# A change to a kernel

A Trainium2 kernel in raw Bass. Each change is traced through the code before it is run; then its result is given, and at the end why.

## The inputs

The reference program's inputs, by name, type and shape:

~~~text
x: float32 [4, 512, 256]
ctx_1024: float32 [4, 1024, 256]
mask_BxSxS2_bf1: bool [4, 512, 1024]
L0_xattn_w_sim: float32 [768]
L0_xattn_b_sim: float32 [1]
L0_xattn_W_qv: float32 [1024, 256]
L0_xattn_b_qv: float32 [256]
L0_ffn_gate_w: float32 [12, 256]
L0_ffn_expert_bias: float32 [12]
L0_ffn_w1: float32 [8, 512, 256]
L0_ffn_w2: float32 [8, 256, 512]
L1_xattn_Wq: float32 [256, 256]
L1_xattn_Wkv: float32 [256, 512]
L1_xattn_Wo: float32 [256, 256]
L1_ffn_Wg: float32 [256, 8]
L1_ffn_alpha: float32 [8]
L1_ffn_ln_w: float32 [8, 256]
L1_ffn_ln_b: float32 [8, 256]
L1_ffn_fc1_w: float32 [8, 256, 1024]
L1_ffn_fc1_b: float32 [8, 1024]
L1_ffn_fc2_w: float32 [8, 1024, 256]
L1_ffn_fc2_b: float32 [8, 256]
~~~

## The kernel

This version passes the check below. Parts that the changes do not touch are left out, as marked.

~~~python
from contextlib import ExitStack
import numpy as np
import concourse.bass as bass
from concourse import mybir
F32 = mybir.dt.float32
BF16 = mybir.dt.bfloat16
F32R = mybir.dt.float32r
I32 = mybir.dt.int32
U8 = mybir.dt.uint8
ALU = mybir.AluOpType
ACT = mybir.ActivationFunctionType
AX = mybir.AxisListType
# ... lines 13 to 17 left out
TB = S // P
# ... lines 19 to 64 left out
def variance(nc, m, dve, stat, cols=slice(0, T), steps=0):
    mean_e, m2_e, mean_o, m2_o = (m.bn[:, cols, k] for k in (1, 2, 4, 5))
    nc.vector.tensor_tensor(m.mean2[:, cols], mean_e, mean_o, ALU.add).then_inc(stat, 1)
    nc.vector.tensor_tensor(m.diff[:, cols], mean_e, mean_o, ALU.subtract).then_inc(stat, 1)
    nc.vector.tensor_tensor(m.m2[:, cols], m2_e, m2_o, ALU.add).then_inc(stat, 1)
    dve.wait_ge(stat, steps + 3)
    nc.vector.tensor_scalar(m.mean[:, cols], m.mean2[:, cols], 0.5, None, ALU.mult).then_inc(stat, 1)
    nc.vector.scalar_tensor_tensor(m.dd[:, cols], m.diff[:, cols], 0.25, m.diff[:, cols], ALU.mult, ALU.mult).then_inc(stat, 1)
    dve.wait_ge(stat, steps + 5)
    nc.vector.scalar_tensor_tensor(m.var[:, cols], m.m2[:, cols], 1.0 / D, m.dd[:, cols], ALU.mult, ALU.add).then_inc(stat, 1)
def inverse_std(nc, m, dve, stat, sqrt_done, cols=slice(0, T), steps=0, roots=1):
    dve.wait_ge(sqrt_done, roots)
    nc.vector.reciprocal(m.rstd[:, cols], m.std[:, cols]).then_inc(stat, 1)
    dve.wait_ge(stat, steps + 7)
def stats_chain(nc, m, dve, stat, sqrt_done, cols=slice(0, T), steps=0, roots=1):
    variance(nc, m, dve, stat, cols, steps)
    inverse_std(nc, m, dve, stat, sqrt_done, cols, steps, roots)
# ... lines 82 to 89 left out
def attention0(nc, m, dram):
    with ExitStack() as ctx:
# ... lines 92 to 133 left out
        names = ("bn_done head_in x_in0 x_in1 wsim_in const_in w_in raw_in00 raw_in01 raw_in10 raw_in11 stat sqrt_done "
# ... lines 135 to 145 left out
        with nc.Block() as block:
# ... lines 147 to 181 left out
            def _(pe):
# ... lines 183 to 217 left out
                def values(b, pair, part):
                    q = b % 2
                    pe.wait_ge(s["pt_lo"], (b * TB + pair * 2 + 2) * 2)
                    if pair == 0 and part == 0:
# ... lines 222 to 226 left out
                    js = range(part * (JC // 2), (part + 1) * (JC // 2))
                    for k in range(KD):
                        ks = slice(k * P, (k + 1) * P)
                        mm = three_passes([(cn_hi[q][:, j, ks], cn_lo[q][:, j, ks], pt_hi[:, j, ts], pt_lo[:, j, ts])
                                           for j in js], av[:, k * S + ts.start:k * S + ts.stop], part == 0, part == 1)
                    if pair and part:
# ... lines 233 to 326 left out
            def _(act):
                def root(cols, steps):
                    act.wait_ge(s["stat"], steps)
                    nc.scalar.activation(m.std[:, cols], m.var[:, cols], ACT.Sqrt,
                                         bias=m.const[:, C_EPS:C_EPS + 1]).then_inc(s["sqrt_done"], 1)
# ... lines 332 to 409 left out
            def _(dve):
# ... lines 411 to 458 left out
                def add_projection(p):
                    dve.wait_ge(s["bias_added"], p + 1)
                    for half in range(2):
                        dve.wait_ge(s["proj_done"], 2 * p + half + 1)
                        xs = m.x[:, p * TB + 2 * half:p * TB + 2 * half + 2, :]
                        nc.vector.tensor_tensor(xs, xs, ex[:, half * 512:(half + 1) * 512].rearrange("p (t d) -> p t d", d=D),
# ... lines 465 to 471 left out
                stats_chain(nc, m, dve, s["stat"], s["sqrt_done"], FIRST, 0, 1)
# ... lines 473 to 482 left out
                stats_chain(nc, m, dve, s["stat"], s["sqrt_done"], REST, 7, 2)
# ... lines 484 to 549 left out
                        norm_enc(b + 2)
                    add_projection(p)
            @block.gpsimd
            def _(pool):
                def split_low(n, hi, lo):
                    for half in range(2):
                        split_low_half(n, hi, lo, half)
                def split_low_half(n, hi, lo, half):
                    pool.wait_ge(s["raw_hi"], n * 2 + half + 1)
                    nc.gpsimd.tensor_tensor(parts_of(lo, half), raw_of(n, half), parts_of(hi, half),
                                            ALU.subtract).then_inc(s["raw_lo"], 1)
                def normal(b, t):
                    g = b * TB + t
                    pool.wait_ge(s["inv_done"], g + 1)
                    apart(m, pool)
                    nc.gpsimd.tensor_scalar(prob[t % 2][:], prob[t % 2][:], rinv[:, g:g + 1], 1.0,
                                            ALU.mult, ALU.mult).then_inc(s["prob_ready"], 1)
                def add_bias(b):
                    pool.wait_ge(s["enc_ready"], b * TB + TB)
                    xs = m.x[:, b * TB:(b + 1) * TB, :]
                    nc.gpsimd.tensor_tensor(xs, xs, bqv[:].unsqueeze(1).broadcast_to([P, TB, D]), ALU.add).then_inc(s["bias_added"], 1)
                nc.gpsimd.memset(zero[:], 0.0).then_inc(s["zero_ready"], 1)
                pool.wait_ge(s["raw_lo"], KD)
                split_low_half(1, cn_hi[0], cn_lo[0], 0)
                normal(0, 0)
                normal(0, 1)
                normal(0, 2)
                pool.wait_ge(s["raw_lo"], 2 * KD)
                split_low_half(2, ct_hi[1], ct_lo[1], 0)
                normal(0, 3)
                pool.wait_ge(s["w_in"], 64)
                add_bias(0)
                for b in range(1, B + 1):
                    p, now, more, q = b - 1, b < B, b < B - 1, b % 2
                    if now:
                        normal(b, 0)
                        if b == 1:
                            pool.wait_ge(s["raw_lo"], 3 * KD)
                        split_low(2 * b + 1, cn_hi[q], cn_lo[q])
                        normal(b, 1)
                        if more:
                            split_low(2 * b + 2, ct_hi[1 - q], ct_lo[1 - q])
                        normal(b, 2)
                    pool.wait_ge(s["hq_a"], p + 1)
                    pool.wait_ge(s["hq_d"], p + 1)
                    nc.gpsimd.tensor_tensor(prod_t[:], enc_t[p % 3][:], hq_t[:], ALU.mult).then_inc(s["prod_ready"], 1)
                    if now:
                        normal(b, 3)
                        add_bias(b)
def attention1(nc, m, dram):
    with ExitStack() as ctx:
        sem = lambda n: nc.alloc_semaphore(name=n)
        sb = lambda n, s, d=F32: ctx.enter_context(nc.sbuf_tensor("c_" + n, s, d))
        ps = lambda n, s: ctx.enter_context(nc.psum_tensor("c_" + n, s, F32))
        xn = m.rows
        xn_hi, xn_lo = (sb(f"xn_{p}", [P, KD, S], F32R) for p in ("hi", "lo"))
        ctx_t = m.stage
        ctx_hi, ctx_lo = (a[:, 0:4, :].rearrange("p (k h) j -> p k (h j)", k=KD) for a in (m.split_hi, m.split_lo))
        wkv_hi, wkv_lo = (a[:, 4:6, :] for a in (m.split_hi, m.split_lo))
        wq_hi, wq_lo = (a[:, 6, :].rearrange("p (k d) -> p k d", k=KD) for a in (m.split_hi, m.split_lo))
        mask = sb("mask", [P, TB, M], U8)
        minf = sb("minf", [P, TB, M], BF16)
        q_hi, q_lo = (sb(f"q_{p}", [P, KD, S], F32R) for p in ("hi", "lo"))
        k_hi, k_lo = (sb(f"k_{p}", [P, KD, M], F32R) for p in ("hi", "lo"))
        v2 = sb("v2", [P, JC, H, 2 * HD], F32R)
        prob = [sb(f"prob{q}", [P, M]) for q in range(4)]
        pt_hi, pt_lo = ([sb(f"pt_{p}{q}", [P, JC, S], F32R) for q in range(2)] for p in ("hi", "lo"))
        att_part = sb("att_part", [P, S])
        att_t = sb("att_t", [P, KD, S])
        att_odd = sb("att_odd", [P, 2 * P])
        wo = sb("wo", [P, KD, D])
        nmax = sb("nmax", [P, 4])
        rsum = sb("rsum", [P, 4])
        rinv = sb("rinv", [P, 4])
        tiles = lambda a: a.rearrange("p (t d) -> p t d", d=D)
        y_of = [(xn[:], tiles(ctx_t[:])), (tiles(prob[0][:]), tiles(prob[1][:])), (tiles(prob[2][:]), tiles(prob[3][:])),
                (tiles(att_t[:].rearrange("p k s -> p (k s)")), xn[:])]
        cols = lambda b, more=1: slice(b * TB, (b + more) * TB)
        sc = [ps(f"sc{q}", [P, M]) for q in range(2)]
        tp = [ps(f"tp{q}", [P, S]) for q in range(2)]
# ... lines 630 to 636 stand in the diff
        UP = 2 * TB
        PIECES = 2 * KD
        def three(a_hi, a_lo, b_hi, b_lo):
            return (a_hi, b_hi), (a_hi, b_lo), (a_lo, b_hi)
        def unit(b, u, side):
            return (b * UP + u) * 2 + side
        def ctx_piece(p):
            half, k = divmod(p, KD)
            return k, slice(half * 512, (half + 1) * 512)
        def ctx_raw(b, p):
            return ctx_t[:, p % 2 * 512:(p % 2 + 1) * 512]
        def heads_out(b, hp, pair):
            if b % 2 and hp == 0 and pair == 0:
                return att_odd[:]
            return att_t[:, hp, pair * 2 * P:(pair + 1) * 2 * P]
        def value_part(n):
            return n // 4, n // 2 % 2, n % 2
        with nc.Block() as block:
            @block.sync
            def _(sp):
                def load_ctx(b, p):
                    k, hs = ctx_piece(p)
                    sp.dma_start(ctx_raw(b, p), dram["ctx_t"][k * P:(k + 1) * P, b * M + hs.start:b * M + hs.stop]
                                 ).then_inc(s[f"ctx_in{p}"], 16)
                def load_mask(b):
                    sp.dma_start(mask[:], dram["mask"][b * S:(b + 1) * S, :]
                                 .rearrange("(t p) j -> p t j", p=P)).then_inc(s["mask_in"], 16)
                def out_rows(b):
                    sp.wait_ge(s["x_ready"], 2 * b + 2)
                    sp.dma_start(dram["out"][b * S:(b + 1) * S, :].rearrange("(t p) d -> p t d", p=P),
                                 m.x[:, b * TB:(b + 1) * TB, :]).then_inc(m.out_ready, 16)
                def load_y(b, k):
                    sp.dma_start(y_of[b][k], dram["ybuf"][k * ROWS + b * S:k * ROWS + (b + 1) * S, :]
                                 .rearrange("(t p) d -> p t d", p=P)).then_inc(s[f"y{b}_in"], 16)
                for k in range(2):
                    load_y(0, k)
                load_mask(0)
                for b in (1, 2):
                    for k in range(2):
                        load_y(b, k)
                load_y(3, 0)
                sp.dma_start(wo[:], dram["Wo"].rearrange("(k p) d -> p k d", p=P)).then_inc(s["wo_in"], 16)
                sp.wait_ge(s["xn_tp"], KD)
                load_y(3, 1)
                sp.wait_ge(s["x_sum"], 2 * TB)
                for b in range(1, B):
                    for p in range(PIECES):
                        if b > 1 or p >= 2:
                            sp.wait_ge(s["ctx_lo"], PIECES * b + p - 1)
                        load_ctx(b, p)
                        if p == 1:
                            sp.wait_ge(s["mfin_ready"], TB * b)
                            load_mask(b)
                            if b == 1:
                                sp.dma_start(m.b1[:], dram["b1"]).then_inc(m.bias_in, 16)
                                sp.dma_start(m.ln_w[:], dram["ln_w"]).then_inc(m.bias_in, 16)
                                sp.dma_start(m.ln_b[:], dram["ln_b"]).then_inc(m.bias_in, 16)
                    if b > 1:
                        out_rows(b - 2)
                out_rows(B - 2)
                sp.dma_start(dram["out"][T * P:(T + 1) * P, :], m.x[:, 0, :]).then_inc(m.out_ready, 16)
                out_rows(B - 1)
            @block.gpsimd
            def _(pool):
                pool.sem_inc(s["minf_ready"], 1)
                pool.sem_inc(s["ctx_lo"], PIECES)
                def ctx_low(b, p):
                    k, hs = ctx_piece(p)
                    pool.wait_ge(s["ctx_hi"], b * PIECES + p + 1)
                    nc.gpsimd.tensor_tensor(ctx_lo[:, k, hs], ctx_raw(b, p), ctx_hi[:, k, hs], ALU.subtract).then_inc(s["ctx_lo"], 1)
                def mask_tile(b, t):
                    if t == 0:
                        pool.wait_ge(s["mask_in"], b * 16 + 16)
                    pool.wait_ge(s["minf_ready"], b * TB + t + 1)
                    apart(m, pool)
                    nc.gpsimd.tensor_scalar(minf[:, t, :], mask[:, t, :], -1.0, BIG, ALU.add, ALU.mult).then_inc(s["mfin_ready"], 1)
                    pool.wait_ge(s["mfin_ready"], b * TB + t + 1)
                    apart(m, pool)
                    nc.gpsimd.tensor_scalar(minf[:, t, :], minf[:, t, :], 10.0, 1.0, ALU.mult, ALU.mult).then_inc(s["minf_ready"], 1)
                def normal(b, u):
                    for side in range(2):
                        n, w = unit(b, u, side), (2 * u + side) % 4
                        pool.wait_ge(s["inv_done"], n + 1)
                        apart(m, pool)
                        nc.gpsimd.tensor_scalar(prob[w][:], prob[w][:], rinv[:, w:w + 1], 1.0,
                                                ALU.mult, ALU.mult).then_inc(s["prob_ready"], 1)
                def add_experts(b, k):
                    part = ((b - 1) * 2 + k) * (TB + 1)
                    pool.wait_ge(s[f"y{b}_in"], 32)
                    apart(m, pool)
                    for t in range(TB):
# ... lines 728 to 735 stand in the diff
                mask_tile(0, 1)
                for k in range(2):
                    add_experts(2, k)
                for b in range(B):
                    for u in range(UP):
                        normal(b, u)
                        if b == 0 and u < 2:
                            add_experts(3, u)
                            mask_tile(0, 2 + u)
                        if b < B - 1:
                            if u in (3, 5):
                                ctx_low(b + 1, u - 3)
                                ctx_low(b + 1, u - 2)
                            if u >= TB:
                                mask_tile(b + 1, u - TB)
            @block.tensor
            def _(pe):
                def three_passes(out, parts):
                    pairs = [p for part in parts for p in three(*part)]
                    for n, (lhs, rhs) in enumerate(pairs):
                        mm = nc.tensor.matmul(out, lhs, rhs, start=(n == 0), stop=(n == len(pairs) - 1))
                    return mm
                def turn_x(k, bank):
                    for t in range(TB):
                        mm = nc.tensor.transpose(bank[:, t * P:(t + 1) * P], xn[:, t, k * P:(k + 1) * P], ident)
                    mm.then_inc(s["xn_tp"], 1)
                def k_proj(c, half, bank):
                    cs = slice(c * P, (c + 1) * P)
                    hs = slice(half * 512, (half + 1) * 512)
                    three_passes(bank, [(wkv_hi[:, k, cs], wkv_lo[:, k, cs], ctx_hi[:, k, hs], ctx_lo[:, k, hs])
                                           for k in range(KD)]).then_inc(s["k_done"], 1)
                def q_proj(c, bank):
                    cs = slice(c * P, (c + 1) * P)
                    three_passes(bank, [(wq_hi[:, k, cs], wq_lo[:, k, cs], xn_hi[:, k, :], xn_lo[:, k, :])
                                           for k in range(KD)]).then_inc(s["q_done"], 1)
                def v_proj(c, bank):
                    for j in range(2):
                        js = slice((c * 2 + j) * P, (c * 2 + j + 1) * P)
                        mm = three_passes(bank[:, j * D:(j + 1) * D],
                                          [(ctx_hi[:, k, js], ctx_lo[:, k, js], wkv_hi[:, k, D:2 * D], wkv_lo[:, k, D:2 * D])
                                           for k in range(KD)])
                    mm.then_inc(s["v_done"], 1)
                def scores(b, u):
                    hp, t = divmod(u, TB)
                    ts = slice(t * P, (t + 1) * P)
                    if t == 0:
                        pe.wait_ge(s["k_lo"], (b * KD + hp) * 2 + 2)
                        pe.wait_ge(s["q_lo"], b * KD + hp + 1)
                    if b or u:
                        pe.wait_ge(s["max_done"], unit(b, u, 0))
                    for half in range(2):
                        hs = slice(half * 512, (half + 1) * 512)
                        for n, (qx, kx) in enumerate(three(q_hi, q_lo, k_hi, k_lo)):
                            for side in range(2):
                                rows = slice(side * HD, (side + 1) * HD)
                                mm = nc.tensor.matmul(sc[side][:, hs], qx[rows, hp, ts], kx[rows, hp, hs],
                                                      start=(n == 0), stop=(n == 2))
                    mm.then_inc(s["qk_done"], 1)
                def turn(b, u, side):
                    n = unit(b, u, side)
                    pe.wait_ge(s["prob_ready"], n + 1)
                    for half, done in enumerate(("tp_lo", "tp_hi")):
                        if n:
                            pe.wait_ge(s["pt_lo"], n * 2 - 1 + half)
                        for j in range(JC // 2):
                            at = half * 512 + j * P
                            mm = nc.tensor.transpose(tp[half][:, j * P:(j + 1) * P], prob[(2 * u + side) % 4][:, at:at + P], ident)
                        mm.then_inc(s[done], 1)
                def values(b, n):
                    hp, pair, side = value_part(n)
                    pe.wait_ge(s["pt_lo"], unit(b, hp * TB + pair * 2 + 1, side) * 2 + 2)
                    if b * 8 + n:
                        pe.wait_ge(s["att_ready"], b * 8 + n)
                    ts = slice(pair * 2 * P, (pair + 1) * 2 * P)
                    for part in range(2):
                        for j in range(JC):
                            mm = nc.tensor.matmul(av[:, side * 2 * P:(side + 1) * 2 * P], v2[:, j, hp * 2 + side, :],
                                                  (pt_hi, pt_lo)[part][side][:, j, ts],
                                                  start=(part == 0 and j == 0), stop=(part == 1 and j == JC - 1))
                    mm.then_inc(s["av_done"], 1)
# ... lines 816 to 826 left out
                pe.wait_ge(s["xn_ready"], TB)
# ... lines 828 to 835 left out
                for b in range(B):
# ... lines 837 to 880 left out
                    if before:
                        pe.wait_ge(s["wo_in"], 16)
# ... lines 883 to 891 left out
                    if more:
                        if before:
                            pe.wait_ge(s["x_ready"], b * 2)
                        pe.wait_ge(s["xn_ready"], b * TB + 2 * TB)
# ... lines 896 to 903 left out
                    if more:
                        pe.wait_ge(s["xn_lo"], b * KD + 2 * KD)
                        pe.wait_ge(s["ctx_lo"], b * PIECES + PIECES + 2)
# ... lines 907 to 909 left out
                    if more:
                        pe.wait_ge(s["k_lo"], b * 4 + 5)
                        pe.wait_ge(s["ctx_lo"], b * PIECES + 2 * PIECES)
# ... lines 913 to 932 left out
            def _(act):
                def x_norm(b, t):
                    act.wait_ge(s["stat"], 15)
                    nc.scalar.activation(xn[:, t, :], m.x[:, ds(b * TB + t, 1), :].rearrange("p a d -> p (a d)"), ACT.Identity,
                                         scale=m.rstd[:, ds(b * TB + t, 1)], bias=m.nmr[:, ds(b * TB + t, 1)]).then_inc(s["xn_ready"], 1)
                def ctx_high(b, p):
# ... lines 939 to 941 left out
                    nc.scalar.activation(ctx_hi[:, k, hs], ctx_raw(b, p), ACT.Copy).then_inc(s["ctx_hi"], 1)
                def x_high(b, k, bank):
                    act.wait_ge(s["xn_tp"], b * KD + k + 1)
# ... lines 945 to 979 left out
                def root(b, more, steps):
                    act.wait_ge(s["stat"], steps)
                    nc.scalar.activation(m.std[:, cols(b, more)], m.var[:, cols(b, more)], ACT.Sqrt,
                                         bias=m.const[:, C_EPS:C_EPS + 1]).then_inc(s["sqrt_done"], 1)
                act.sem_inc(s["ctx_hi"], PIECES)
# ... lines 985 to 999 left out
                        k_high(b, 1, 0, xb[:])
                    high_and_exp(b, 0)
                    if before:
                        head_part(b - 1, 5)
                        k_high(b, 1, 1, xb[:])
                        high_parts(b - 1, 7, 1)
                    q_high(b, 1, xb)
                    high_and_exp(b, 1)
                    if before:
                        head_part(b - 1, 6)
                    high_parts(b, 0, 1)
                    if before:
                        head_part(b - 1, 7)
                    if before:
                        v_high(b, 0, xb[:])
                    high_parts(b, 1, 0)
                    exponentials(b, 2, 0)
                    if before:
                        v_high(b, 1, xb[:])
                    exponentials(b, 2, 1)
                    high_parts(b, 1, 1)
                    if before:
                        v_high(b, 2, xb[:])
                        v_high(b, 3, xb[:])
                    high_and_exp(b, 3)
                    head_part(b, 0)
                    high_parts(b, 2, 1)
                    if b == 0:
                        root(1, B - 1, 13)
                    if more:
                        ctx_high(b + 1, 0)
                        ctx_high(b + 1, 1)
                        if b:
                            x_norm(b + 1, 0)
                    high_and_exp(b, 4)
                    head_part(b, 1)
                    high_parts(b, 3, 1)
                    if more:
                        for t in range(1 if b else 0, TB):
                            x_norm(b + 1, t)
                    if more:
                        x_high(b + 1, 0, xb)
                    high_and_exp(b, 5)
                    head_part(b, 2)
                    if more:
                        x_high(b + 1, 1, xb)
                    high_parts(b, 4, 1)
                    if more:
                        ctx_high(b + 1, 2)
                        ctx_high(b + 1, 3)
                    if more:
                        k_high(b + 1, 0, 0, xb[:])
                    high_and_exp(b, 6)
                    head_part(b, 3)
                    if more:
                        k_high(b + 1, 0, 1, xb[:])
                    high_parts(b, 5, 1)
                    if more:
                        q_high(b + 1, 0, xb)
                    high_and_exp(b, 7)
                    head_part(b, 4)
                    high_parts(b, 6, 1)
                high_parts(B - 1, 7, 0)
                head_part(B - 1, 5)
                high_parts(B - 1, 7, 1)
                for n in (6, 7):
                    head_part(B - 1, n)
                nc.scalar.activation(m.spare1[:], m.const[:, C_EPS:C_EPS + 1], ACT.Sqrt)
            @block.vector
            def _(dve):
                def x_low(b, k, bank):
                    dve.wait_ge(s["xn_hi"], b * KD + k + 1)
                    nc.vector.tensor_tensor(xn_lo[:, k, :], bank[:], xn_hi[:, k, :], ALU.subtract).then_inc(s["xn_lo"], 1)
                def add_experts(n):
                    t, k = n % TB, n // TB
                    if n == 0:
                        dve.wait_ge(s["y0_in"], 32)
                    if k:
                        dve.wait_ge(s["x_sum"], n - TB + 1)
                    nc.vector.scalar_tensor_tensor(m.x[:, t, :], y_of[0][k][:, t, :], m.g[:, k, t:t + 1], m.x[:, t, :],
                                                   ALU.mult, ALU.add).then_inc(s["x_sum"], 1)
                def summed(b):
                    if b:
                        dve.wait_ge(s["sum_p"], b * 2 * (TB + 1))
                    else:
                        dve.wait_ge(s["x_sum"], 2 * TB)
                    batch_stats(nc, m, b).then_inc(s["x_bn"], 1)
                def k_low(b, c, half, bank):
                    hs = slice(half * 512, (half + 1) * 512)
                    dve.wait_ge(s["k_hi"], (b * KD + c) * 2 + half + 1)
                    nc.vector.tensor_tensor(k_lo[:, c, hs], bank, k_hi[:, c, hs], ALU.subtract).then_inc(s["k_lo"], 1)
                def q_low(b, c, bank):
                    dve.wait_ge(s["q_hi"], b * KD + c + 1)
                    nc.vector.scalar_tensor_tensor(q_lo[:, c, :], bank[:], SCALE, q_hi[:, c, :],
                                                   ALU.mult, ALU.subtract).then_inc(s["q_lo"], 1)
                def v_low(b, c, bank):
                    dve.wait_ge(s["v_hi"], b * 4 + c + 1)
                    js = slice(2 * c, 2 * c + 2)
                    nc.vector.tensor_tensor(v2[:, js, :, HD:2 * HD], bank.rearrange("p (j h d) -> p j h d", h=H, d=HD),
                                            v2[:, js, :, 0:HD], ALU.subtract).then_inc(s["v_lo"], 1)
                def maximum(b, u, side):
                    t, w = u % TB, (2 * u + side) % 4
                    if side == 0:
                        dve.wait_ge(s["qk_done"], b * UP + u + 1)
                        dve.wait_ge(s["minf_ready"], b * TB + t + 2)
                    apart(m, dve)
                    nc.vector.tensor_tensor_reduce(out=prob[w][:], in0=sc[side][:], in1=minf[:, t, :], scale=-1.0,
                                                   scalar=BIG, op0=ALU.add, op1=ALU.min,
                                                   accum_out=nmax[:, w:w + 1]).then_inc(s["max_done"], 1)
                def invert(b, u, side):
                    w = (2 * u + side) % 4
                    dve.wait_ge(s["exp_done"], unit(b, u, side) + 1)
                    nc.vector.reciprocal(rinv[:, w:w + 1], rsum[:, w:w + 1]).then_inc(s["inv_done"], 1)
                def low_parts(b, u, side):
                    t = u % TB
                    for half in range(2):
                        js = slice(half * 4, half * 4 + 4)
                        dve.wait_ge(s["pt_hi"], unit(b, u, side) * 2 + half + 1)
                        nc.vector.tensor_tensor(pt_lo[side][:, js, t * P:(t + 1) * P], tp[half][:].rearrange("p (j i) -> p j i", i=P),
                                                pt_hi[side][:, js, t * P:(t + 1) * P], ALU.subtract).then_inc(s["pt_lo"], 1)
                def head_sum(b, n):
                    hp, pair, side = value_part(n)
                    mine = slice(0, HD) if side == 0 else slice(HD, P)
                    ts = slice(pair * 2 * P, (pair + 1) * 2 * P)
                    dve.wait_ge(s["att_half"], b * 8 + n + 1)
                    nc.vector.tensor_tensor(heads_out(b, hp, pair)[mine, :], av[mine, side * 2 * P:(side + 1) * 2 * P], att_part[mine, ts],
                                            ALU.add).then_inc(s["att_ready"], 1)
                def add_projection(b, half, bank):
                    dve.wait_ge(s["proj_done"], b * 2 + half + 1)
                    xs = m.x[:, ds(b * TB + 2 * half, 2), :]
                    nc.vector.tensor_tensor(xs, xs, bank[:].rearrange("p (t d) -> p t d", d=D),
                                            ALU.add).then_inc(s["x_ready"], 1)
                def new_stats(b):
                    dve.wait_ge(s["x_ready"], b * 2 + 2)
                    batch_stats(nc, m, b)
                def both_maxima(b, u):
                    maximum(b, u, 0)
                    maximum(b, u, 1)
                def low_and_inverse(b, u):
                    if u:
                        low_parts(b, u - 1, 0)
                    elif b:
                        low_parts(b - 1, 7, 0)
                    invert(b, u, 0)
                    invert(b, u, 1)
                def late_scale(b, more, steps, roots):
                    inverse_std(nc, m, dve, s["stat"], s["sqrt_done"], cols(b, more), steps, roots)
                    nc.vector.scalar_tensor_tensor(m.nmr[:, cols(b, more)], m.mean[:, cols(b, more)], -1.0, m.rstd[:, cols(b, more)],
                                                   ALU.mult, ALU.mult).then_inc(s["stat"], 1)
                for n in range(2 * TB):
                    add_experts(n)
                summed(0)
                dve.wait_ge(s["x_bn"], 1)
                stats_chain(nc, m, dve, s["stat"], s["sqrt_done"], cols(0))
                for t in range(TB):
                    normalise(nc, m, xn[:, t, :], t).then_inc(s["xn_ready"], 1)
                k_low(0, 0, 0, xb[:])
                k_low(0, 0, 1, av[:])
                for k in range(KD):
                    x_low(0, k, tp[k])
                k_low(0, 1, 0, sc[0][:, 0:512])
                k_low(0, 1, 1, sc[0][:, 512:1024])
                v_low(0, 0, sc[1][:, 0:512])
                v_low(0, 1, sc[1][:, 512:1024])
                q_low(0, 0, xb)
                v_low(0, 2, av[:])
                for b in range(B):
                    before, more = b > 0, b < B - 1
                    if b == 0:
                        dve.wait_ge(s["sum_p"], 2 * (TB + 1))
                    both_maxima(b, 0)
                    if before:
                        k_low(b, 1, 0, xb[:])
                    else:
                        v_low(0, 3, tp[0][:])
                    low_and_inverse(b, 0)
                    if before:
                        k_low(b, 1, 1, xb[:])
                        head_sum(b - 1, 5)
                        low_parts(b - 1, 7, 1)
                    else:
                        summed(1)
                    if b == 0:
                        dve.wait_ge(s["sum_p"], 4 * (TB + 1))
                    both_maxima(b, 1)
                    q_low(b, 1, xb)
                    low_and_inverse(b, 1)
                    if before:
                        head_sum(b - 1, 6)
                    low_parts(b, 0, 1)
                    if before:
                        head_sum(b - 1, 7)
                    if b == 0:
                        summed(2)
                    both_maxima(b, 2)
                    if before:
                        v_low(b, 0, xb[:])
                    low_parts(b, 1, 0)
                    invert(b, 2, 0)
                    if before:
                        v_low(b, 1, xb[:])
                    invert(b, 2, 1)
                    low_parts(b, 1, 1)
                    if before:
                        v_low(b, 2, xb[:])
                    if b == 0:
                        summed(3)
                        dve.wait_ge(s["x_bn"], B)
                        variance(nc, m, dve, s["stat"], cols(1, B - 1), 7)
                    both_maxima(b, 3)
                    if before:
                        v_low(b, 3, xb[:])
                    low_and_inverse(b, 3)
                    head_sum(b, 0)
                    low_parts(b, 2, 1)
                    both_maxima(b, 4)
                    if b == 0:
                        late_scale(1, B - 1, 7, 2)
                    if before:
                        add_projection(b - 1, 0, xb)
                    low_and_inverse(b, 4)
                    if before:
                        add_projection(b - 1, 1, xb)
                    head_sum(b, 1)
                    low_parts(b, 3, 1)
                    both_maxima(b, 5)
                    if more:
                        x_low(b + 1, 0, xb)
                    low_and_inverse(b, 5)
                    if more:
                        x_low(b + 1, 1, xb)
                    head_sum(b, 2)
                    low_parts(b, 4, 1)
                    both_maxima(b, 6)
                    if more:
                        k_low(b + 1, 0, 0, xb[:])
                    low_and_inverse(b, 6)
                    if more:
                        k_low(b + 1, 0, 1, xb[:])
                    head_sum(b, 3)
                    low_parts(b, 5, 1)
                    both_maxima(b, 7)
                    if more:
                        q_low(b + 1, 0, xb)
                    low_and_inverse(b, 7)
                    head_sum(b, 4)
                    low_parts(b, 6, 1)
                    if before:
                        new_stats(b - 1)
                low_parts(B - 1, 7, 0)
                head_sum(B - 1, 5)
                low_parts(B - 1, 7, 1)
                for n in (6, 7):
                    head_sum(B - 1, n)
                add_projection(B - 1, 0, xb)
                add_projection(B - 1, 1, tp[1])
                new_stats(B - 1)
def experts(nc, m, dram, layer):
    first = layer == 0
    ne = 12 if first else E
    F = 512 if first else 1024
    FC = F // P
    FH = FC // 2
    HC = FH * P
    WL = LANES if first else 2
    PAIRS = T // 2
    TPX = 3
# ... lines 1267 to 1271 left out
    with ExitStack() as ctx:
# ... lines 1273 to 1359 left out
        names = ("w_in b2_in stat sqrt_done xn_act xn_dve xn_tp xn_t logit_done logit_ready "
# ... lines 1361 to 1374 left out
        def flat_part(tile, part):
            return tile[:, ds(part, 1), :].rearrange("p a j -> p (a j)")
# ... lines 1377 to 1385 left out
        with nc.Block() as block:
            @block.sync
            def _(sp):
# ... lines 1389 to 1410 left out
                if not first:
                    sp.wait_ge(s["xn_out"], 32)
                    sp.wait_ge(s["xn_tp"], PAIRS)
# ... lines 1414 to 1480 left out
            def _(act):
# ... lines 1482 to 1490 left out
                act.wait_ge(s["stat"], 6)
                nc.scalar.activation(m.std[:], m.var[:], ACT.Sqrt, bias=m.const[:, C_EPS:C_EPS + 1]).then_inc(s["sqrt_done"], 1)
                act.wait_ge(s["stat"], 8)
# ... lines 1494 to 1496 left out
                for i in range(PAIRS):
                    act.wait_ge(s["xn_tp"], i + 1)
# ... lines 1499 to 1517 left out
                def step(n, j, turn):
# ... lines 1519 to 1537 left out
                    if first:
                        part = split_part(n, j, turn)
                        if part is not None:
                            act.wait_ge(s["raw_in"], 48)
                            nc.scalar.activation(flat_part(m.split_hi, part), flat_part(raw, part), ACT.Copy).then_inc(s["split_hi"], 1)
# ... lines 1543 to 1546 left out
            def _(pe):
# ... lines 1548 to 1550 left out
                def turn_pair(i):
# ... lines 1552 to 1561 left out
                    mm.then_inc(s["xn_tp"], 1)
# ... lines 1563 to 1656 left out
            def _(dve):
# ... lines 1658 to 1662 left out
                stats_chain(nc, m, dve, s["stat"], s["sqrt_done"])
                V.scalar_tensor_tensor(m.nmr[:], m.mean[:], -1.0, m.rstd[:], ALU.mult, ALU.mult).then_inc(s["stat"], 1)
# ... lines 1665 to 1818 left out
                def step(n, j, turn):
# ... lines 1820 to 1824 left out
                    if first:
                        part = split_part(n, j, turn)
                        if part is not None:
                            dve.wait_ge(s["split_hi"], part + 1)
                            V.tensor_tensor(flat_part(m.split_lo, part), flat_part(raw, part), flat_part(m.split_hi, part),
# ... lines 1830 to 1913 left out
~~~

## The check

Each version is built for the chip and then run in the instruction-level simulator with its race detector on. The run must end, and the outputs must be finite and agree with the reference within bounds. A version can fail by a data race, a semaphore race, a deadlock, NaN or inf, wrong values, a read of memory that it has not written, or a refusal by the build. The simulator fills memory that was never written with NaN and refuses most reads of bytes that still belong to an earlier tile.

## Change 1, to the kernel above

~~~diff
--- before.py
+++ after.py
@@ -630,7 +630,7 @@
         xb = ps("xb", [P, S])
         av = ps("av", [P, S])
         ident = m.const[:, C_IDENT:C_IDENT + P]
-        names = ("wo_in y0_in y1_in y2_in y3_in x_sum sum_p x_bn stat sqrt_done ctx_in0 ctx_in1 ctx_in2 ctx_in3 mask_in mfin_ready minf_ready ctx_hi ctx_lo xn_ready xn_tp "
+        names = ("wo_in y0_in y1_in y2_in y3_in x_sum sum_p sum_d x_bn stat sqrt_done ctx_in0 ctx_in1 ctx_in2 ctx_in3 mask_in mfin_ready minf_ready ctx_hi ctx_lo xn_ready xn_tp "
                  "xn_hi xn_lo q_done q_hi q_lo k_done k_hi k_lo v_done v_hi v_lo qk_done max_done exp_done inv_done prob_ready "
                  "tp_lo tp_hi pt_hi pt_lo av_done att_half att_ready proj_done x_ready").split()
         s = {n: sem("c_" + n) for n in names}
@@ -728,8 +728,7 @@
                         nc.gpsimd.tensor_scalar(y_of[b][k][:, t, :], y_of[b][k][:, t, :], m.g[:, k, b * TB + t:b * TB + t + 1],
                                                 1.0, ALU.mult, ALU.mult).then_inc(s["sum_p"], 1)
                     pool.wait_ge(s["sum_p"], part + TB)
-                    xs = m.x[:, b * TB:(b + 1) * TB, :]
-                    nc.gpsimd.tensor_tensor(xs, xs, y_of[b][k], ALU.add).then_inc(s["sum_p"], 1)
+                    nc.gpsimd.dma_start(m.x[:, b * TB:(b + 1) * TB, :], y_of[b][k], accum_op=ALU.add).then_inc(s["sum_d"], 16)
                 mask_tile(0, 0)
                 for k in range(2):
                     add_experts(1, k)
~~~

### Trace

1. The diff.
 - Hunk 1 adds one name, `sum_d`, to the semaphore list of `attention1`, so one more semaphore is allocated through `sem("c_" + n)`. No buffer, bank or shape changes.
 - Hunk 2, in the GpSimd `add_experts(b, k)`, removes the `tensor_tensor` add of `y_of[b][k]` into `m.x`, which incremented `sum_p` by 1. In its place is a GpSimd-issued accumulating DMA from `y_of[b][k]` into `m.x[:, b * TB:(b + 1) * TB, :]`, which increments `sum_d` by 16.

2. Hunk 1. Is `sum_d` a clean name? It goes into `s` through the comprehension, and its only printed use is the new `.then_inc(s["sum_d"], 16)`. It is a semaphore of its own, fed only by DMAs in steps of 16, so it mixes with no compute increment. No printed line waits on it. The kernel's semaphore total cannot be formed from the printed lines, and growth is one.

3. Is the new DMA legal? The Trainium skill's page on DMA bandwidth and descriptors ties accumulation during a DMA to the GpSimd queue, which is the queue used here. For b=1, k=0 the source is `tiles(prob[0][:])`, [128, 4, 256] fp32 from a [P, 1024] tile. The destination is four of the 256-wide slots of `m.x`, the shape that the removed add used. The dtype of `m.x` is in left-out lines; nothing printed suggests a cast. Both sides are SBUF, partition first, with no repeated destination element.

4. What does the removed block take with it? The old add gave each call TB tensor_scalar increments plus one, so TB + 1 = 5, given TB = 4 (`nmax` is [P, 4] and `w` is modulo 4 for another reason; `rearrange("(t p) ...")` with xs of half pairs `2 * half:+2` gives TB = 4). The arithmetic that depends on 5 remains:
 - `part = ((b - 1) * 2 + k) * (TB + 1)`
 - `pool.wait_ge(s["sum_p"], part + TB)`
 - `dve.wait_ge(s["sum_p"], 2 * (TB + 1))`, `4 * (TB + 1)`, and `b * 2 * (TB + 1)` in `summed`.

5. GpSimd run by hand.
 - `mask_tile(0, 0)` waits on `mask_in`, fed by `load_mask(0)`, and on `minf_ready` 1, given by the initial `sem_inc`. It proceeds.
 - `add_experts(1, 0)`: part 0. `y1_in` reaches 32 from the two early loads. Four tensor_scalars bring `sum_p` to 4; the wait is for 0 + 4 = 4, met. The DMA is issued; `sum_p` stays 4.
 - `add_experts(1, 1)`: part 5. Four more tensor_scalars bring `sum_p` to 8. The wait is for 5 + 4 = 9.

6. Can anything else raise `sum_p` to 9? The only printed increment is on the `tensor_scalar` in this function. The GpSimd, Sync and Vector blocks are printed apart from nothing that names it; some PE and ACT lines are left out. In the version before, the pool's own increments per call were exactly 5, matching `part`, so the constants count this queue alone. After the change the supply is 4 per call, short by 1 at the second call. Later calls, which would have supplied more, stand behind this wait on the same in-order queue, so GpSimd stops for good.

7. The rest of the machine. The Vector queue waits at `b == 0` for `sum_p` 2 * 5 = 10 before `both_maxima(0, 0)`; the value is 8, so it stops too. Scores, exponentials and the pool's `normal` then have no producer. The final output DMAs wait on `x_ready`, which depends on `add_projection` on Vector. This is a standstill with no exit on any schedule.

8. Does a race precede it? The issued DMA reads `prob[0]` after `sum_p` 4 confirms its scaling, so completion, not mere issue order, covers that read. It read-modify-writes `m.x` slots 4 to 7. Vector's `add_experts(n)` touches slots 0 to 3 only. `summed(1)` reads slots 4 to 7 but waits for `sum_p` 10, and `both_maxima(0, 0)` would overwrite `prob[0]` only after the same 10; neither is reached. The second DMA on the same slots, unordered with the first since nothing waits on `sum_d`, would be a lost-update hazard under that DMA page, yet it stands behind the wait for 9. So that ordering fault is real but not met.

9. Weighing. Certain on every schedule: GpSimd waits for `sum_p` 9 with 8 available. Latent behind it: no wait on `sum_d` before reads of `m.x`, reuse of the `prob` tiles, or the second accumulate. No illegal operand shows. The forecast is a deadlock, met at the second `add_experts` call.

Verdict before the run: it deadlocks (chance of passing: 2 in 100).

### Result

The version deadlocked.

~~~text
DeadlockException: Deadlock detected!
simulate(): machine quiescent with 52 timeline(s) still parked — deadlock:
  core 0 I-4983: parked on SemWait { wait: SyncWait { sync_type: semaphore, id: 120, ant_name: Some("c_mfin_ready"), wait_mode: sem_ge_imm, wait_value: Some(4), wait_reg: None }, receive_overhead_ns: 0 }
  core 0 I-5046: parked on SemWait { wait: SyncWait { sync_type: semaphore, id: 110, ant_name: Some("c_sum_p"), wait_mode: sem_ge_imm, wait_value: Some(9), wait_reg: None }, receive_overhead_ns: 8 }
  core 0 I-5496: parked on SemWait { wait: SyncWait { sync_type: semaphore, id: 138, ant_name: Some("c_max_done"), wait_mode: sem_ge_imm, wait_value: Some(2), wait_reg: None }, receive_overhead_ns: 29 }
~~~

## Trying a fix

Steps 4 to 6 found it: `c_sum_p` parked at `wait_value` 9 is GpSimd's `part + TB` with 8 supplied. `c_mfin_ready` 4 is Sync and `c_max_done` 2 is PE, both downstream; only three of 52 entries are printed. Step 8's unguarded accumulates need `sum_d` waits.

~~~diff
--- before.py
+++ after.py
@@ -722,5 +722,6 @@
                                                 ALU.mult, ALU.mult).then_inc(s["prob_ready"], 1)
                 def add_experts(b, k):
-                    part = ((b - 1) * 2 + k) * (TB + 1)
+                    call = (b - 1) * 2 + k
+                    part = call * TB
                     pool.wait_ge(s[f"y{b}_in"], 32)
                     apart(m, pool)
@@ -729,4 +730,6 @@
                                                 1.0, ALU.mult, ALU.mult).then_inc(s["sum_p"], 1)
                     pool.wait_ge(s["sum_p"], part + TB)
+                    if call:
+                        pool.wait_ge(s["sum_d"], call * 16)
                     nc.gpsimd.dma_start(m.x[:, b * TB:(b + 1) * TB, :], y_of[b][k], accum_op=ALU.add).then_inc(s["sum_d"], 16)
                 mask_tile(0, 0)
@@ -1080,5 +1083,5 @@
                 def summed(b):
                     if b:
-                        dve.wait_ge(s["sum_p"], b * 2 * (TB + 1))
+                        dve.wait_ge(s["sum_d"], b * 2 * 16)
                     else:
                         dve.wait_ge(s["x_sum"], 2 * TB)
@@ -1166,5 +1169,5 @@
                     before, more = b > 0, b < B - 1
                     if b == 0:
-                        dve.wait_ge(s["sum_p"], 2 * (TB + 1))
+                        dve.wait_ge(s["sum_d"], 2 * 16)
                     both_maxima(b, 0)
                     if before:
@@ -1180,5 +1183,5 @@
                         summed(1)
                     if b == 0:
-                        dve.wait_ge(s["sum_p"], 4 * (TB + 1))
+                        dve.wait_ge(s["sum_d"], 4 * 16)
                     both_maxima(b, 1)
                     q_low(b, 1, xb)
~~~

Each call now supplies and expects four `sum_p` counts. One accumulate is in flight at a time, so each multiple of 16 in `sum_d` names finished transfers. Vector waits for 32 and 64 before overwriting `prob`, and for 32, 64 and 96 before statistics; the last also protects `att_t` and `xn`. The remaining risks are a left-out `sum_p` wait and the simulator's handling of the accumulating DMA, both judged small. Chance of passing: 88 in 100.

The patched version passed the check.

The run confirms that the recounted `sum_p` and the `sum_d` waits pass together; no hunk ran alone, and the patched version was not run on a chip. The patch cures the standstill and keeps the accumulating DMA. It gives up overlap between accumulates of different batches, whose bytes differ; the shared `sum_d` needs that order so that 32 and 64 are exact. The printed lines show no other place to mend.

## Why change 1 failed

A wait for at least a count can end only if increments that do not stand behind it reach that count; the Trainium skill's hang page lists unsatisfiable semaphore waits as a hang cause. Before the change the `tensor_tensor` add supplied the last increment of each call, and its completion both met the constants and ordered the readers of `m.x`. A chip would hang too (not run).

The trace in hindsight. The forecast was right. Step 5 decided it, with step 6 excluding other increments. One statement is false. Step 7 says "Scores, exponentials and the pool's `normal` then have no producer"; `scores(0, 0)` skips the `max_done` wait because of `if b or u:`, and PE is parked at the wait of `scores(0, 1)`, so the first scores were issued. Step 4's TB = 4 rested partly on a guess, since S is left out; the parked value 9, which is 2·TB + 1, settles it. The second fault that steps 8 and 9 name, two unordered accumulates and readers without a wait on `sum_d`, is absent from the patched version, which waits on `sum_d` before each later accumulate and before Vector proceeds. No run tested that hazard.

To carry over. When a compute instruction is replaced by a DMA with its own semaphore, recount every wait on the old semaphore, those of the issuing queue first, and see that every later access to the bytes the DMA writes, and every later write to the bytes it reads, is ordered after its completion.
